# A change to a kernel

A Trainium2 kernel in Tile. Each change is traced through the code before it is run; then its result is given, and at the end why.

## The inputs

From the reference program:

~~~python
kernel_name = 'mk_conv_seq_d2_conv_nhwc128_c3e75e'
~~~

The reference program's inputs, by name, type and shape:

~~~text
x: float32 [8, 128, 128, 128]
L0_conv_w_qkv: float32 [128, 384]
L0_conv_w_out: float32 [128, 128]
L0_conv_b_out: float32 [128]
L0_conv_gamma: float32 [128]
L0_conv_beta: float32 [128]
L1_conv_Win: float32 [128, 512]
L1_conv_conv_w: float32 [256, 1, 3, 3]
L1_conv_conv_b: float32 [256]
L1_conv_Wxproj: float32 [256, 10]
L1_conv_dt_weight: float32 [4, 256, 8]
L1_conv_A_log: float32 [1024, 1]
L1_conv_D_param: float32 [1024]
L1_conv_dt_bias: float32 [1024]
L1_conv_gamma: float32 [256]
L1_conv_beta: float32 [256]
L1_conv_Wout: float32 [256, 128]
~~~

## The kernel

This version passes the check below. Lines that stand in the diff are not repeated here, as marked.

~~~python
from contextlib import ExitStack
import concourse.bass as bass
import concourse.tile as tile
from concourse import mybir
# ... lines 5 to 10 stand in the diff
PSUM = bass.MemoryType.PSUM
DRAM = bass.MemoryType.DRAM
P = 128
B = 8
H = W = 128
L = H * W
NH, HD = 4, 32
NC2 = 2
R = 8
K = 4
GW = 4
GN = GW * H
NG = W // GW
CH = 1024
CW = CH // H
NCH = L // CH
# ... lines 27 to 38 stand in the diff
            if 0 <= t - lag < n:
                stage(t - lag)
# ... lines 41 to 47 stand in the diff
    wp = ctx.enter_context(tc.tile_pool(name="l0w", bufs=3))
    sm = ctx.enter_context(tc.tile_pool(name="l0s", bufs=4))
    ps = ctx.enter_context(tc.tile_pool(name="l0p", bufs=7, space=PSUM))
    psc = ctx.enter_context(tc.tile_pool(name="l0pc", bufs=1, space=PSUM))
    ident = const.tile([P, P], F32, name="ident")
    make_identity(nc, ident)
    ones = const.tile([P, P], F32, name="ones")
    nc.vector.memset(ones, 1.0)
    half = const.tile([P, GW], F32, name="half")
# ... lines 57 to 62 stand in the diff
    for i in range(GW):
        nc.sync.dma_start(bb[:, i, :], b_out.to_broadcast([P, P]))
    gb = const.tile([P, 2], F32, name="gb")
    nc.sync.dma_start(gb[:, 0:1], gamma)
    nc.sync.dma_start(gb[:, 1:2], beta)
    mean = const.tile([P, 2], F32, name="mean")
    nc.vector.tensor_reduce(mean[:, 0:1], wo, AX.X, ALU.add)
    nc.vector.tensor_reduce(mean[:, 1:2], bb[:, 0, :], AX.X, ALU.add)
    nc.vector.tensor_scalar(mean, mean, 1.0 / P, None, ALU.mult)
    nc.vector.tensor_scalar(wo, wo, mean[:, 0:1], None, ALU.subtract)
    nc.vector.tensor_scalar(bb, bb, mean[:, 1:2], None, ALU.subtract)
    vts, ctxs = [], []
    for i in range(3):
        vt = const.tile([P, GW, P + 1], F32, name=f"vt{i}")
        nc.vector.memset(vt[:, :, P : P + 1], 1.0)
        vts.append(vt)
    for i in range(2):
        cn = const.tile([P, P], F32, name=f"ctxn{i}")
        nc.vector.memset(cn, 0.0)
        ctxs.append(cn)
    def load(b):
        x = xp.tile([P, W, H], F32, name="x")
        for i in range(8):
# ... lines 86 to 98 stand in the diff
        nc.vector.tensor_scalar(dg, ident, m, None, ALU.mult)
        pm = ps.tile([P, P], F32, name="pm", tag="ps")
        nc.tensor.matmul(pm, ones, dg, start=True, stop=True)
        mb = sm.tile([P, 1, P], F32, name="mb", bufs=2)
        nc.scalar.copy(mb[:, 0, :], pm)
        return mb
    def context(b, x, mb):
        pc = psc.tile([P, P + 1], F32, name="pc")
        eks = {}
        def project(g):
            xg = x[:, g * GW : (g + 1) * GW, :]
            pk = ps.tile([P, GW, P], F32, name="pkT", tag="ps")
            nc.tensor.matmul(pk, wq[:, P : 2 * P], xg, start=True, stop=True)
            pv = ps.tile([P, GW, P], F32, name="pvT", tag="ps")
            nc.tensor.matmul(pv, wq[:, 2 * P : 3 * P], xg, start=True, stop=True)
            eks[g] = ek = wp.tile([P, GW, P], F32, name="ek")
            nc.vector.tensor_tensor(ek, pk, mb.to_broadcast([P, GW, P]), ALU.subtract)
            nc.scalar.copy(vts[g % 3][:, :, 0:P], pv)
            nc.scalar.activation(ek, ek, AF.Exp)
        def add(g):
            ek = eks.pop(g)
            for i in range(GW):
                nc.tensor.matmul(
                    pc, ek[:, i, :], vts[g % 3][:, i, :],
                    start=(g == 0 and i == 0), stop=(g == NG - 1 and i == GW - 1),
                )
        pipeline(NG, deepest_first(project, add))
        rs = sm.tile([P, 1], F32, name="rs")
        nc.vector.reciprocal(rs, pc[:, P : P + 1])
        cn = ctxs[b % 2]
        for h in range(NH):
            s = slice(HD * h, HD * h + HD)
# ... lines 131 to 137 stand in the diff
            qm = sm.tile([P, GW * NH, 1], F32, name="qm")
            nc.vector.tensor_reduce(qm, pq, AX.X, ALU.max)
            qs[g] = q = wp.tile([P, GW * NH, HD], F32, name="q", bufs=4)
            nc.vector.tensor_tensor(q, pq, qm.to_broadcast([P, GW * NH, HD]), ALU.subtract)
            nc.scalar.activation(q, q, AF.Exp)
        def normalize(g):
            q = qs[g]
            t = sm.tile([P, GW * NH, 1], F32, name="qs")
            nc.vector.tensor_reduce(t, q, AX.X, ALU.add)
            nc.vector.reciprocal(t, t)
            nc.gpsimd.tensor_tensor(q, q, t.to_broadcast([P, GW * NH, HD]), ALU.mult)
        def through_wo(g):
            q = qs.pop(g).rearrange("p (w n) d -> p w (n d)", w=GW)
            pg = ps.tile([P, GW, P], F32, name="pg", tag="ps")
            for i in range(GW):
                nc.tensor.matmul(pg[:, i, :], q[:, i, :], wo, start=True, stop=True)
            gs[g] = gt = wp.tile([P, GW, P], F32, name="gt")
            nc.scalar.copy(gt, pg)
        def through_context(g):
            po = ps.tile([P, GW, P], F32, name="po", tag="ps")
            nc.tensor.matmul(po, cn, gs.pop(g), start=True, stop=True)
            os[g] = o = wp.tile([P, GW, P], F32, name="o", bufs=5)
            nc.vector.tensor_tensor(o, po, bb, ALU.add)
            vs[g] = sq = wp.tile([P, GW, P], F32, name="sq")
            nc.scalar.activation(sq, o, AF.Square)
        def variance(g):
            var = sm.tile([P, GW], F32, name="var")
            nc.vector.tensor_reduce(var, vs[g], AX.X, ALU.add)
            nc.gpsimd.tensor_scalar(var, var, 1.0 / P, EPS0, ALU.mult, ALU.add)
            vs[g] = rstd = sm.tile([P, GW, 1], F32, name="rstd")
            nc.gpsimd.tensor_tensor(rstd[:, :, 0], var, half, ALU.pow)
        def scale(g):
            o = os[g]
            nc.vector.tensor_tensor(o, o, vs.pop(g).to_broadcast([P, GW, P]), ALU.mult)
        def finish(g):
            o = os.pop(g)
# ... lines 174 to 200 stand in the diff
    io = ctx.enter_context(tc.tile_pool(name="l1i", bufs=2))
    wp = ctx.enter_context(tc.tile_pool(name="l1w", bufs=6))
    ps = ctx.enter_context(tc.tile_pool(name="l1p", bufs=4, space=PSUM))
    ident = const.tile([P, P], F32, name="ident1")
# ... lines 205 to 210 stand in the diff
    nc.sync.dma_start(cw, conv_w.rearrange("(c p) t -> p c t", p=P))
    cb = const.tile([P, NC2], F32, name="cb")
# ... lines 213 to 218 stand in the diff
        nc.gpsimd.memset(xb, 0.0)
        xbs.append(xb)
        xd = const.tile([P, CH], F32, name=f"xd{i}")
        nc.gpsimd.memset(xd, 0.0)
# ... lines 223 to 246 stand in the diff
            x1s[g] = t = io.tile([P, CH], F32, name="x1t", bufs=1)
            nc.sync.dma_start(t, x1[b][:, g * CH : g * CH + CH])
        def project(g):
            x = x1s.pop(g)
            xb = xbs[g % 2]
            for c in range(NC2):
                px = ps.tile([P, CW, H], F32, name="pxb", tag="ps")
                for hf in range(2):
                    nc.tensor.matmul(
                        px[:, hf * 4 : hf * 4 + 4, :], wi[:, c * P : c * P + P],
                        x[:, hf * 512 : hf * 512 + 512], start=True, stop=True,
                    )
                nc.scalar.copy(xb[:, c, 1 : CW + 1, 1 : H + 1], px)
            inner = slice(1, H + 1)
            if g == 0:
                nc.gpsimd.memset(xb[:, :, 0, :], 0.0)
            else:
                old = xbs[(g - 1) % 2]
                nc.scalar.copy(old[:, :, CW + 1, inner], xb[:, :, 1, inner])
# ... lines 266 to 281 stand in the diff
            accs[g] = []
            for c in range(NC2):
                acc = wp.tile([P, CW, H], F32, name="acc", tag="w")
                nc.scalar.activation(acc, at(g, c, 0, 0), AF.Copy, scale=cw[:, c, 4:5])
                for dh in (-1, 0, 1):
                    t = 3 * (dh + 1)
                    tap = io.tile([P, CW, H], F32, name="tap", bufs=3)
                    nc.scalar.activation(tap, at(g, c, -1, dh), AF.Copy, scale=cw[:, c, t : t + 1])
                    nc.gpsimd.tensor_tensor(acc, acc, tap, ALU.add)
                accs[g].append(acc)
        def conv_next(g):
            for c, acc in enumerate(accs[g]):
                for dw, dh in ((0, -1), (0, 1), (1, -1), (1, 0), (1, 1)):
                    t = 3 * (dh + 1) + dw + 1
                    nc.vector.scalar_tensor_tensor(
                        acc, at(g, c, dw, dh), cw[:, c, t : t + 1], acc, ALU.mult, ALU.add
                    )
        def finish(g):
# ... lines 300 to 310 stand in the diff
                nc.sync.dma_start(ubs[b, NAT, c][:, g * CH : g * CH + CH], ub)
        pipeline(
            NCH,
            [
                (0, load), (2, conv_back), (3, finish), (5, by_b),
# ... lines 316 to 562 stand in the diff
    "L0_conv_gamma", "L0_conv_beta", "L1_conv_conv_b", "L1_conv_A_log", "L1_conv_D_param",
    "L1_conv_gamma", "L1_conv_beta",
)
def _laid_out(name, v):
    if name == "x":
        return v.transpose(0, 3, 2, 1)
    if name == "L1_conv_dt_weight":
        return v.transpose(0, 2, 1)
    if name == "L1_conv_conv_w":
        return v.reshape(v.shape[0], 9)
    if name in _ROWS:
        return v.reshape(1, -1)
    if name in _COLUMNS:
        return v.reshape(-1, 1)
    return v
def kernel(**inputs):
    import numpy as np
    import concourse.bacc as bacc
    from concourse.bass_utils import run_bass_kernel_spmd
    nc = bacc.Bacc("TRN2", target_bir_lowering=False, num_devices=1)
    arrays, args = {}, {}
    for name, v in inputs.items():
        v = np.ascontiguousarray(_laid_out(name, np.asarray(v)))
        arrays[f"in_{name}"] = v
        args[name] = nc.dram_tensor(f"in_{name}", v.shape, mybir.dt.from_np(v.dtype), kind="ExternalInput").ap()
    out = nc.dram_tensor("out_0", (B, H, W, P), F32, kind="ExternalOutput").ap()
    with tile.TileContext(nc) as tc:
        tile_kernel(tc, args, out)
    r = run_bass_kernel_spmd(nc, [arrays], core_ids=[0])
    return r.results[0]["out_0"]
~~~

## The check

Each version is built for the chip and then run in the instruction-level simulator with its race detector on. The run must end, and the outputs must be finite and agree with the reference within bounds. A version can fail by a data race, a semaphore race, a deadlock, NaN or inf, wrong values, a read of memory that it has not written, or a refusal by the build. The simulator fills memory that was never written with NaN and refuses most reads of bytes that still belong to an earlier tile. Tile gives a tile its slot at its first write; tiles of one tag take their slots in the order in which the code first writes them, while other ready work may be reordered; a deadlock over slots is found when the kernel is built.

## Change 1, to the kernel above

~~~diff
--- before.py
+++ after.py
@@ -5,6 +5,7 @@
 from concourse.masks import make_identity
 from concourse._compat import with_exitstack
 F32 = mybir.dt.float32
+BF16 = mybir.dt.bfloat16
 AF = mybir.ActivationFunctionType
 ALU = mybir.AluOpType
 AX = mybir.AxisListType
@@ -27,12 +28,11 @@
 EPS0 = 1e-3
 EPS1 = 1e-5
 NAT, TURN = 0, 1
-def load_exp_ln_tables(nc):
-    nc.scalar.add_instruction(
-        mybir.InstLoadActFuncSet(
-            name=nc.get_next_instruction_name(), act_func_set_id=6, engine=mybir.EngineType.Activation
-        )
-    )
+def split3(nc, parts, x):
+    for j in range(3):
+        nc.vector.tensor_copy(parts[j], x)
+        if j < 2:
+            nc.vector.tensor_tensor(x, x, parts[j], ALU.subtract)
 def pipeline(n, stages):
     for t in range(n + max(lag for lag, _ in stages)):
         for lag, stage in stages:
@@ -41,7 +41,7 @@
 def deepest_first(*stages):
     return [(i, s) for i, s in reversed(list(enumerate(stages)))]
 @with_exitstack
-def layer0(ctx: ExitStack, tc, xT, w_qkv, w_out, b_out, gamma, beta, x1):
+def layer0(ctx: ExitStack, tc, xT, w_qkv, w_out, b_out, gamma, beta, win, x1, zs):
     nc = tc.nc
     const = ctx.enter_context(tc.tile_pool(name="l0c", bufs=1))
     xp = ctx.enter_context(tc.tile_pool(name="l0x", bufs=2))
@@ -57,6 +57,8 @@
     nc.vector.memset(half, -0.5)
     wq = const.tile([P, 3 * P], F32, name="wq")
     nc.sync.dma_start(wq, w_qkv)
+    wz = const.tile([P, NC2 * P], F32, name="wz")
+    nc.sync.dma_start(wz, win[:, NC2 * P :])
     wo = const.tile([P, P], F32, name="wo")
     nc.sync.dma_start(wo, w_out)
     bb = const.tile([P, GW, P], F32, name="bb")
@@ -86,13 +88,26 @@
             s = slice(16 * i, 16 * i + 16)
             nc.sync.dma_start(x[:, s, :], xT[b, :, s, :])
         return x
-    def row_max(x):
+    def gate(b, x, g):
+        v = x.rearrange("p w h -> p h w") if b % K >= 2 else x
+        z = wp.tile([P, NC2, GW, P], F32, name="z", bufs=2)
+        for c in range(NC2):
+            pz = ps.tile([P, GW, P], F32, name="pz", tag="ps")
+            nc.tensor.matmul(
+                pz, wz[:, c * P : c * P + P], v[:, g * GW : (g + 1) * GW, :], start=True, stop=True
+            )
+            nc.scalar.activation(z[:, c], pz, AF.Silu)
+        dst = zs[b].rearrange("c p l -> p c l")[:, :, g * GN : g * GN + GN]
+        nc.sync.dma_start(dst, z.rearrange("p c w h -> p c (w h)"))
+    def row_max(x, gate_of):
         mx = sm.tile([P, NG], F32, name="mx", bufs=2)
         for g in range(NG):
             pk = ps.tile([P, GW, P], F32, name="pk", tag="ps")
             for i in range(GW):
                 nc.tensor.matmul(pk[:, i, :], x[:, g * GW + i, :], wq[:, P : 2 * P], start=True, stop=True)
             nc.vector.tensor_reduce(mx[:, g : g + 1], pk, AX.XY, ALU.max)
+            if gate_of:
+                gate(*gate_of, g)
         m = sm.tile([P, 1], F32, name="m")
         nc.vector.tensor_reduce(m, mx, AX.X, ALU.max)
         dg = sm.tile([P, P], F32, name="dg", bufs=2)
@@ -131,7 +146,7 @@
             nc.vector.tensor_scalar(cn[s, s], pc[s, s], rs[s, :], HD**-0.5, ALU.mult, ALU.mult)
         return cn
     def attend(b, x, cn):
-        qs, gs, os, vs, xs = {}, {}, {}, {}, {}
+        qs, gs, os, vs = {}, {}, {}, {}
         def query(g):
             pq = ps.tile([P, GW * NH, HD], F32, name="pq", tag="ps")
             nc.tensor.matmul(pq, wq[:, 0:P], x[:, g * GW : (g + 1) * GW, :], start=True, stop=True)
@@ -174,27 +189,28 @@
             pt = ps.tile([P, GW, P], F32, name="pt", tag="ps")
             for i in range(GW):
                 nc.tensor.transpose(pt[:, i, :], o[:, i, :], ident)
-            if g % 2 == 0:
-                xs[g // 2] = wp.tile([P, 2, GW, P], F32, name="x1t")
-            y = xs[g // 2][:, g % 2]
+            y = wp.tile([P, GW, P], F32, name="x1t")
             nc.scalar.activation(y, pt, AF.Identity, bias=gb[:, 1:2], scale=gb[:, 0:1])
-            nc.gpsimd.tensor_tensor(y, y, x[:, g * GW : (g + 1) * GW, :], ALU.add)
+            xg = x[:, g * GW : (g + 1) * GW, :]
+            nc.gpsimd.tensor_tensor(xg, y, xg, ALU.add)
             if g % 2 == 1:
-                t = xs.pop(g // 2).rearrange("p a w h -> p (a w h)")
+                t = x[:, (g - 1) * GW : (g + 1) * GW, :].rearrange("p w h -> p (w h)")
                 nc.sync.dma_start(x1[b][:, (g - 1) * GN : (g + 1) * GN], t)
         pipeline(
             NG,
             deepest_first(query, normalize, through_wo, through_context, variance, scale, finish),
         )
-    x = load(0)
+    x, before = load(0), None
     for b in range(B):
+        mb = row_max(x, before)
         nxt = load(b + 1) if b + 1 < B else None
-        mb = row_max(x)
         cn = context(b, x, mb)
         attend(b, x, cn)
-        x = nxt
+        x, before = nxt, (b, x)
+    for g in range(NG):
+        gate(*before, g)
 @with_exitstack
-def layer1_front(ctx: ExitStack, tc, x1, win, conv_w, conv_b, wxp, us, ubs, xds, zs):
+def layer1_front(ctx: ExitStack, tc, x1, win, conv_w, conv_b, wxp, d_par, ubs, xds, xps, gs):
     nc = tc.nc
     const = ctx.enter_context(tc.tile_pool(name="l1c", bufs=1))
     big = ctx.enter_context(tc.tile_pool(name="l1b", bufs=1))
@@ -205,6 +221,8 @@
     make_identity(nc, ident)
     bsel = const.tile([P, P], F32, name="bsel")
     nc.vector.tensor_copy(bsel, ident[:, R : R + 1].to_broadcast([P, P]))
+    one3 = const.tile([3, P], BF16, name="one3")
+    nc.vector.memset(one3, 1.0)
     wi = const.tile([P, 4 * P], F32, name="wi")
     nc.sync.dma_start(wi, win)
     cw = const.tile([P, NC2, 9], F32, name="cw")
@@ -213,6 +231,8 @@
     nc.sync.dma_start(cb, conv_b.rearrange("(c p) o -> p (c o)", p=P))
     wx = const.tile([P, NC2, R + 2], F32, name="wx")
     nc.sync.dma_start(wx, wxp.rearrange("(c p) r -> p c r", p=P))
+    sd = const.tile([P, K, NC2], F32, name="sd")
+    nc.sync.dma_start(sd, d_par.rearrange("(k c p) o -> p k (c o)", p=P, c=NC2))
     xbs, xdt = [], []
     for i in range(2):
         xb = const.tile([P, NC2, CW + 2, H + 2], F32, name=f"xb{i}")
@@ -223,24 +243,6 @@
         xdt.append(xd)
     ures = big.tile([P, NC2, L], F32, name="ures")
     uturn = ures.rearrange("p c (w h) -> p c h w", h=H)
-    def rows(b, order, i, u):
-        px = ps.tile([P, CH], F32, name="px", tag="ps")
-        for hf in range(2):
-            for c in range(NC2):
-                nc.tensor.matmul(
-                    px[0 : R + 2, hf * 512 : hf * 512 + 512], wx[:, c, :], u(c, hf),
-                    start=(c == 0), stop=(c == NC2 - 1),
-                )
-        xd = xdt[i % 2]
-        nc.scalar.copy(xd[0 : R + 2, :], px[0 : R + 2, :])
-        nc.sync.dma_start(xds[b, order, :, i * CH : i * CH + CH], xd[0 : R + 2, :])
-        return xd
-    def spread(xd):
-        pb = ps.tile([P, CH], F32, name="pb", tag="ps")
-        for hf in range(2):
-            s = slice(hf * 512, hf * 512 + 512)
-            nc.tensor.matmul(pb[:, s], bsel, xd[:, s], start=True, stop=True)
-        return pb
     def natural(b):
         x1s, xd, accs = {}, {}, {}
         def load(g):
@@ -266,16 +268,6 @@
                 nc.scalar.copy(xb[:, :, 0, inner], old[:, :, CW, inner])
             if g == NCH - 1:
                 nc.gpsimd.memset(xb[:, :, CW + 1, :], 0.0)
-            for c in range(NC2):
-                pz = ps.tile([P, CH], F32, name="pz", tag="ps")
-                for hf in range(2):
-                    s = slice(hf * 512, hf * 512 + 512)
-                    nc.tensor.matmul(
-                        pz[:, s], wi[:, (2 + c) * P : (3 + c) * P], x[:, s], start=True, stop=True
-                    )
-                    z = io.tile([P, 512], F32, name="z")
-                    nc.scalar.activation(z, pz[:, s], AF.Silu)
-                    nc.sync.dma_start(zs[b, c][:, g * CH + hf * 512 : g * CH + hf * 512 + 512], z)
         def at(g, c, dw, dh):
             return xbs[g % 2][:, c, 1 + dw : 1 + dw + CW, 1 + dh : 1 + dh + H]
         def conv_back(g):
@@ -300,11 +292,22 @@
             for c, acc in enumerate(accs.pop(g)):
                 u = ures[:, c, g * CH : g * CH + CH]
                 nc.scalar.activation(u, acc.rearrange("p w h -> p (w h)"), AF.Silu, bias=cb[:, c : c + 1])
-                nc.sync.dma_start(us[b, NAT, c][:, g * CH : g * CH + CH], u)
         def by_rows(g):
-            xd[g] = rows(b, NAT, g, lambda c, hf: ures[:, c, g * CH + hf * 512 : g * CH + hf * 512 + 512])
+            px = ps.tile([P, CH], F32, name="px", tag="ps")
+            for hf in range(2):
+                s = slice(hf * 512, hf * 512 + 512)
+                for c in range(NC2):
+                    u = ures[:, c, g * CH + hf * 512 : g * CH + hf * 512 + 512]
+                    nc.tensor.matmul(px[0 : R + 2, s], wx[:, c, :], u, start=(c == 0), stop=(c == NC2 - 1))
+            xd[g] = t = xdt[g % 2]
+            nc.scalar.copy(t[0 : R + 2, :], px[0 : R + 2, :])
+            nc.sync.dma_start(xds[b][:, g * CH : g * CH + CH], t[0 : R + 2, :])
         def by_b(g):
-            pb = spread(xd.pop(g))
+            t = xd.pop(g)
+            pb = ps.tile([P, CH], F32, name="pb", tag="ps")
+            for hf in range(2):
+                s = slice(hf * 512, hf * 512 + 512)
+                nc.tensor.matmul(pb[:, s], bsel, t[:, s], start=True, stop=True)
             for c in range(NC2):
                 ub = wp.tile([P, CH], F32, name="ub", tag="w")
                 nc.vector.tensor_tensor(ub, ures[:, c, g * CH : g * CH + CH], pb, ALU.mult)
@@ -316,247 +319,347 @@
                 (1, project), (4, by_rows), (2, conv_next),
             ],
         )
+    def split(b):
+        half = (R + 2) // 2
+        for i in range(2):
+            r = slice(i * half, i * half + half)
+            x = wp.tile([P, half, H], F32, name="xw", tag="w")
+            nc.sync.dma_start(x, xds[b].rearrange("r (w h) -> w r h", h=H)[:, r, :])
+            pt = ps.tile([P, half, P], F32, name="ptx", tag="ps")
+            for j in range(half):
+                nc.tensor.transpose(pt[:, j, :], x[:, j, :], ident)
+            y = wp.tile([P, half, W], F32, name="xh", tag="w")
+            nc.scalar.copy(y, pt)
+            for order, v in ((TURN, y), (NAT, x)):
+                q = io.tile([P, 3, half, P], BF16, name="parts", tag="tap", bufs=3)
+                split3(nc, [q[:, j] for j in range(3)], v)
+                dst = xps[b, order].rearrange("j r (a e) -> a j r e", e=P)
+                for j in range(3):
+                    nc.sync.dma_start(dst[:, j, r, :], q[:, j])
     def turned(b):
-        xd = {}
-        def part(i, c, hf=None):
-            if hf is None:
-                return uturn[:, c, i * CW : i * CW + CW, :]
-            return uturn[:, c, i * CW + hf * 4 : i * CW + hf * 4 + 4, :]
-        def by_rows(i):
-            xd[i] = rows(b, TURN, i, lambda c, hf: part(i, c, hf))
+        g, s = b % 2, b // 2
+        def uf(c, i):
+            m = NCH - 1 - i if s % 2 == 1 else i
+            if s >= 2:
+                v = uturn[:, c, m * CW : m * CW + CW, :]
+            else:
+                v = ures[:, c, m * CH : m * CH + CH].rearrange("p (a b) -> p a b", b=H)
+            return v[:, ::-1, ::-1] if s % 2 == 1 else v
+        def sums(i):
             for c in range(NC2):
-                ut = wp.tile([P, CW, W], F32, name="ut", tag="w")
-                (nc.scalar.copy if c else nc.vector.tensor_copy)(ut, part(i, c))
-                nc.sync.dma_start(us[b, TURN, c][:, i * CH : i * CH + CH], ut.rearrange("p h w -> p (h w)"))
+                t = wp.tile([P, CW, H], F32, name="g", tag="w")
+                d = sd[:, s, c : c + 1]
+                dst = gs[g, c][:, i * CH : i * CH + CH].rearrange("p (a b) -> p a b", b=H)
+                if s == 0:
+                    nc.scalar.activation(t, uf(c, i), AF.Copy, scale=d)
+                else:
+                    nc.sync.dma_start(t, dst)
+                    nc.vector.scalar_tensor_tensor(t, uf(c, i), d, t, ALU.mult, ALU.add)
+                nc.sync.dma_start(dst, t)
         def by_b(i):
-            pb = spread(xd.pop(i))
+            br = io.tile([3, CH], BF16, name="br", tag="z")
+            nc.sync.dma_start(br, xps[b, TURN, :, R, i * CH : i * CH + CH])
+            pb = ps.tile([P, CW, W], F32, name="pbt", tag="ps")
+            for hf in range(2):
+                nc.tensor.matmul(
+                    pb[:, hf * 4 : hf * 4 + 4, :], one3, br[:, hf * 512 : hf * 512 + 512],
+                    start=True, stop=True,
+                )
             for c in range(NC2):
                 ub = wp.tile([P, CW, W], F32, name="ubt", tag="w")
-                nc.vector.tensor_tensor(ub, part(i, c), pb.rearrange("p (h w) -> p h w", w=W), ALU.mult)
+                nc.vector.tensor_tensor(ub, uturn[:, c, i * CW : i * CW + CW, :], pb, ALU.mult)
                 nc.sync.dma_start(ubs[b, TURN, c][:, i * CH : i * CH + CH], ub.rearrange("p h w -> p (h w)"))
-        pipeline(NCH, deepest_first(by_rows, by_b))
+        split(b)
+        for i in range(NCH):
+            sums(i)
+        for i in range(NCH):
+            by_b(i)
     for b in range(B):
         natural(b)
         turned(b)
 @with_exitstack
-def layer1_scan(ctx: ExitStack, tc, us, ubs, xds, zs, dtw, dtb, a_log, d_par, gamma, beta, w_out, out):
+def layer1_scan(ctx: ExitStack, tc, ubs, xps, zs, gs, dtw, dtb, a_log, gamma, beta, w_out, out):
     nc = tc.nc
     const = ctx.enter_context(tc.tile_pool(name="l2c", bufs=1))
     big = ctx.enter_context(tc.tile_pool(name="l2b", bufs=1))
     wp = ctx.enter_context(tc.tile_pool(name="l2w", bufs=3))
-    op = ctx.enter_context(tc.tile_pool(name="l2o", bufs=1))
     sm = ctx.enter_context(tc.tile_pool(name="l2s", bufs=4))
-    pd = ctx.enter_context(tc.tile_pool(name="l2pd", bufs=2, space=PSUM))
-    pe = ctx.enter_context(tc.tile_pool(name="l2pe", bufs=2, space=PSUM))
+    px = ctx.enter_context(tc.tile_pool(name="l2px", bufs=3, space=PSUM))
+    pe = ctx.enter_context(tc.tile_pool(name="l2pe", bufs=1, space=PSUM))
+    dram = ctx.enter_context(tc.tile_pool(name="l2d", bufs=1, space=DRAM))
     tc.strict_bb_all_engine_barrier()
-    load_exp_ln_tables(nc)
     sa = const.tile([P, K, NC2], F32, name="sa")
     nc.sync.dma_start(sa, a_log.rearrange("(k c p) o -> p k (c o)", p=P, c=NC2))
     nc.scalar.activation(sa, sa, AF.Exp)
     nc.vector.tensor_scalar(sa, sa, -1.0, None, ALU.mult)
-    sd = const.tile([P, K, NC2], F32, name="sd")
-    nc.sync.dma_start(sd, d_par.rearrange("(k c p) o -> p k (c o)", p=P, c=NC2))
+    D2 = 2 * P
+    wparts = dram.tile([3, R, K, D2], BF16, name="wparts")
+    bparts = dram.tile([3, K, D2], BF16, name="bparts")
+    for dst, src, rows in ((wparts, dtw.rearrange("k r d -> r k d"), R), (bparts, dtb.rearrange("o (k d) -> o k d", d=D2), 1)):
+        x = wp.tile([rows, K, D2], F32, name="w32", tag="sp", bufs=5)
+        nc.sync.dma_start(x, src)
+        q = wp.tile([rows, 3, K, D2], BF16, name="w16", tag="ub", bufs=4)
+        split3(nc, [q[:, j] for j in range(3)], x)
+        for j in range(3):
+            if rows == 1:
+                nc.sync.dma_start(dst[j : j + 1], q[:, j])
+            else:
+                nc.sync.dma_start(dst[j], q[:, j])
+    NR = 9 * R
     half = const.tile([P, GW], F32, name="half2")
     nc.vector.memset(half, -0.5)
     rws, dws = [], []
+    for i in range(3):
+        t = const.tile([P, CH], BF16, name=f"rows{i}")
+        nc.gpsimd.memset(t, 0.0)
+        nc.gpsimd.memset(t[64:96, :], 1.0)
+        rws.append(t)
     for i in range(2):
-        t = const.tile([P, CH], F32, name=f"rows{i}")
-        nc.gpsimd.memset(t, 0.0)
-        nc.gpsimd.memset(t[0 : R + 1, :], 1.0)
-        rws.append(t)
-        t = const.tile([P, 2 * P], F32, name=f"dtw{i}")
+        t = const.tile([P, D2], BF16, name=f"dtw{i}")
         nc.gpsimd.memset(t, 0.0)
         dws.append(t)
+    csel = const.tile([P, P], BF16, name="csel")
+    nc.gpsimd.memset(csel, 0.0)
+    nc.gpsimd.memset(csel[96:99, :], 1.0)
     wg = const.tile([P, NC2, P], F32, name="wg")
     nc.sync.dma_start(wg, w_out.rearrange("(c p) m -> p c m", p=P))
     gb = const.tile([P, 2, NC2], F32, name="gb2")
     nc.sync.dma_start(gb[:, 0, :], gamma.rearrange("(c p) o -> p (c o)", p=P))
     nc.sync.dma_start(gb[:, 1, :], beta.rearrange("(c p) o -> p (c o)", p=P))
-    pb = pe.tile([P, P], F32, name="pbw", tag="pm")
+    mean = const.tile([P, 1], F32, name="mean2")
+    nc.vector.memset(mean, 1.0 / (NC2 * P))
+    means = wp.tile([P, P], F32, name="means", tag="sq", bufs=1)
+    nc.vector.memset(means, 1.0 / (NC2 * P))
+    pb = pe.tile([P, P], F32, name="pbw", tag="pt")
     for c in range(NC2):
-        bt = sm.tile([P, P], F32, name="bt", bufs=1)
+        bt = wp.tile([P, P], F32, name="bt", tag="z", bufs=3)
         nc.vector.tensor_copy(bt, gb[:, 1, c : c + 1].to_broadcast([P, P]))
         nc.tensor.matmul(pb, bt, wg[:, c, :], start=(c == 0), stop=(c == NC2 - 1))
     bw = const.tile([P, P], F32, name="bw")
     nc.vector.tensor_copy(bw, pb)
     for c in range(NC2):
         nc.vector.tensor_scalar(wg[:, c, :], wg[:, c, :], gb[:, 0, c : c + 1], None, ALU.mult)
-    mean = const.tile([P, P], F32, name="mean2")
-    nc.vector.memset(mean, 1.0 / (NC2 * P))
+    pb = pe.tile([P, P], F32, name="pbm", tag="pt")
+    for c in range(NC2):
+        nc.tensor.matmul(pb, means, wg[:, c, :], start=(c == 0), stop=(c == NC2 - 1))
+    for c in range(NC2):
+        nc.vector.tensor_tensor(wg[:, c, :], wg[:, c, :], pb, ALU.subtract)
     y = big.tile([P, NC2, L], F32, name="y")
     yturn = y.rearrange("p c (w h) -> p c h w", h=H)
-    n_dw = 0
     class Slot:
-        def __init__(self, o, s, first):
-            nonlocal n_dw
-            self.o, self.s, self.first = o, s, first
+        def __init__(self, n, o, s):
+            self.o, self.s = o, s
             self.b, self.k = o // 4 + 2 * s, o % 4
             self.back = self.k % 2 == 1
             self.order = NAT if self.k >= 2 else TURN
             self.dt_image, dt_dir = 2 * self.k + self.b // 4, self.b % 4
             self.dt_order = NAT if dt_dir >= 2 else TURN
             self.dt_turned_back = self.back != (dt_dir % 2 == 1)
-            self.y_turned_back = self.back != (s % 2 == 1)
-            self.y_order = NAT if s >= 2 else TURN
-            self.dw = dws[n_dw % 2]
-            n_dw += 1
-            self.state = [None, None]
+            self.y_turned = (self.order == TURN) != (s >= 2)
+            self.y_back = s % 2 == 1
+            self.dw = dws[n % 2]
         def weights(self):
-            nc.sync.dma_start(self.dw[0:R, :], dtw[self.k])
-            nc.sync.dma_start(self.dw[R : R + 1, :], dtb[:, self.s * 2 * P : (self.s + 1) * 2 * P])
+            w = self.dw
+            for i in range(3):
+                for j in range(3):
+                    at = 24 * j + 8 * i
+                    nc.sync.dma_start(w[at : at + R, :], wparts[j, :, self.k, :])
+            nc.sync.dma_start(w[NR : NR + 3, :], bparts[:, self.s, :])
         def at(self, i):
             return NCH - 1 - i if self.back else i
-        def y_at(self, c, i):
-            m = self.at(i)
-            if self.y_turned_back:
-                m = NCH - 1 - m
-            if self.y_order == NAT:
-                v = y[:, c, m * CH : m * CH + CH].rearrange("p (a b) -> p a b", b=H)
+        def y_at(self, i, hf):
+            m = 2 * self.at(i) + hf
+            if self.y_back:
+                m = 2 * NCH - 1 - m
+            if self.y_turned:
+                v = yturn[:, :, m * GW : m * GW + GW, :]
             else:
-                v = yturn[:, c, m * CW : m * CW + CW, :]
-            return v[:, ::-1, ::-1] if self.y_turned_back else v
+                v = y[:, :, m * GN : m * GN + GN].rearrange("p c (a b) -> p c a b", b=H)
+            return v[:, :, ::-1, ::-1] if self.y_back else v
     units = []
     for o in range(B):
-        slots = [2, 0, 1, 3] if o % 2 == 0 else [3, 0, 1, 2]
-        for n, s in enumerate(slots):
-            sl = Slot(o, s, n == 0)
-            units += [(sl, i, c) for i in range(NCH) for c in range(NC2)]
-    ut, ubt, sp, da, xs, cs, pds = {}, {}, {}, {}, {}, {}, {}
+        for s in ([3, 0, 1, 2] if o % 4 < 2 else [1, 2, 3, 0]):
+            sl = Slot(len(units) // NCH, o, s)
+            units += [(sl, i) for i in range(NCH)]
+    ubt, sp, da, st = {}, {}, {}, {}
+    def fill_y(o, m):
+        nc.sync.dma_start(y[:, :, m * CH : m * CH + CH], gs[o // 4].rearrange("c p l -> p c l")[:, :, m * CH : m * CH + CH])
     def load(n):
-        sl, i, c = units[n]
+        sl, i = units[n]
         m = sl.at(i)
-        if c == 0:
-            if i == 0:
-                sl.weights()
-            rw = rws[(n // 2) % 2]
-            md = NCH - 1 - m if sl.dt_turned_back else m
-            nc.sync.dma_start(rw[0:R, :], xds[sl.dt_image, sl.dt_order, 0:R, md * CH : md * CH + CH])
-            cs[n // 2] = cm = wp.tile([P, CH], F32, name="cm", tag="c", bufs=2)
-            row = xds[sl.b, sl.order, R + 1 : R + 2, m * CH : m * CH + CH]
-            nc.sync.dma_start(cm, row.to_broadcast([P, CH]))
-        ut[n] = wp.tile([P, CH], F32, name="ut", tag="u", bufs=4)
-        nc.sync.dma_start(ut[n], us[sl.b, sl.order, c][:, m * CH : m * CH + CH])
-        ubt[n] = wp.tile([P, CH], F32, name="ubt", tag="ub", bufs=4)
-        nc.sync.dma_start(ubt[n], ubs[sl.b, sl.order, c][:, m * CH : m * CH + CH])
-    def delta(n):
-        sl, i, c = units[n]
-        rw = rws[(n // 2) % 2]
-        pds[n] = p = pd.tile([P, CH], F32, name="pd")
+        if i == 0:
+            sl.weights()
+        rw = rws[n % 3]
+        md = NCH - 1 - m if sl.dt_turned_back else m
+        for j in range(3):
+            src = xps[sl.dt_image, sl.dt_order, :, 0:R, md * CH : md * CH + CH]
+            for q in range(3):
+                nc.sync.dma_start(rw[24 * j + 8 * q : 24 * j + 8 * q + 8, :], src[q])
+        nc.sync.dma_start(rw[96:99, :], xps[sl.b, sl.order, :, R + 1, m * CH : m * CH + CH])
+        ubt[n] = wp.tile([P, NC2, CH], F32, name="ubt", tag="ub", bufs=4)
+        nc.sync.dma_start(ubt[n], ubs[sl.b, sl.order].rearrange("c p l -> p c l")[:, :, m * CH : m * CH + CH])
+    def delta(n, c):
+        sl, i = units[n]
+        rw = rws[n % 3]
+        da[n, c] = p = px.tile([P, CH], F32, name="px")
         for hf in range(2):
             if sl.dt_turned_back:
                 src = rw[:, (1 - hf) * 512 : (1 - hf) * 512 + 512][:, ::-1]
             else:
                 src = rw[:, hf * 512 : hf * 512 + 512]
             nc.tensor.matmul(p[:, hf * 512 : hf * 512 + 512], sl.dw[:, c * P : c * P + P], src, start=True, stop=True)
-        sp[n] = t = wp.tile([P, CH], F32, name="sp", tag="sp")
-        nc.scalar.activation(t, p, AF.Abs)
-        nc.scalar.activation(t, t, AF.Exp, scale=-1.0)
-        nc.scalar.activation(t, t, AF.Ln, bias=1.0)
-    def decay(n):
-        sl, i, c = units[n]
-        t = sp[n]
-        nc.vector.scalar_tensor_tensor(t, pds.pop(n), 0.0, t, ALU.max, ALU.add)
-        da[n] = d = wp.tile([P, CH], F32, name="da", tag="da")
-        nc.scalar.activation(d, t, AF.Exp, scale=sa[:, sl.s, c : c + 1])
-        nc.gpsimd.tensor_tensor(ubt[n], ubt[n], t, ALU.mult)
-    def scan(n):
-        sl, i, c = units[n]
-        x, e = da.pop(n), ubt.pop(n)
-        start = 0.0 if i == 0 else sl.state[c]
+        sp[n, c] = t = wp.tile([P, CH], F32, name="sp", tag="sp", bufs=5)
+        nc.scalar.activation(t, p, AF.Softplus)
+    def decay(n, c):
+        sl, i = units[n]
+        nc.scalar.activation(da[n, c], sp.pop((n, c)), AF.Exp, scale=sa[:, sl.s, c : c + 1])
+    def weigh(n, c):
+        nc.gpsimd.tensor_tensor(ubt[n][:, c, :], ubt[n][:, c, :], sp[n, c], ALU.mult)
+    def scan(n, c):
+        sl, i = units[n]
+        x, e = da.pop((n, c)), ubt[n][:, c, :]
+        start = 0.0 if i == 0 else st[n - 1][:, c : c + 1]
         if sl.back:
-            nc.vector.tensor_tensor_scan(x[:, ::-1], x[:, ::-1], e[:, ::-1], start, ALU.mult, ALU.add)
+            nc.vector.tensor_tensor_scan(e[:, ::-1], x[:, ::-1], e[:, ::-1], start, ALU.mult, ALU.add)
         else:
-            nc.vector.tensor_tensor_scan(x, x, e, start, ALU.mult, ALU.add)
-        xs[n] = x
-    def emit(n):
-        sl, i, c = units[n]
-        x, t, u = xs.pop(n), sp.pop(n), ut.pop(n)
+            nc.vector.tensor_tensor_scan(e, x, e, start, ALU.mult, ALU.add)
+    def state(n):
+        sl, i = units[n]
+        st.pop(n - 1, None)
         if i < NCH - 1:
-            sl.state[c] = st = sm.tile([P, 1], F32, name="state")
-            nc.scalar.copy(st, x[:, 0:1] if sl.back else x[:, CH - 1 : CH])
-        nc.vector.tensor_tensor(t, x, cs[n // 2], ALU.mult)
-        d = sd[:, sl.s, c : c + 1]
-        t3, u3 = (v.rearrange("p (a b) -> p a b", b=H) for v in (t, u))
-        if sl.first:
-            nc.vector.scalar_tensor_tensor(sl.y_at(c, i), u3, d, t3, ALU.mult, ALU.add)
-        else:
-            nc.vector.scalar_tensor_tensor(t, u, d, t, ALU.mult, ALU.add)
-            nc.gpsimd.tensor_tensor(sl.y_at(c, i), sl.y_at(c, i), t3, ALU.add)
-    pms, pos = {}, {}
+            st[n] = t = sm.tile([P, NC2], F32, name="state")
+            nc.vector.tensor_copy(t, ubt[n][:, :, 0 if sl.back else CH - 1])
+    cps = {}
+    def spread(n, hf):
+        cps[n, hf] = p = pe.tile([P, 1, GN], F32, name="pc")
+        nc.tensor.matmul(p[:, 0, :], csel, rws[n % 3][:, hf * 512 : hf * 512 + 512], start=True, stop=True)
+    def emit(n, hf):
+        h = ubt[n][:, :, hf * 512 : hf * 512 + 512]
+        nc.vector.tensor_tensor(h, h, cps.pop((n, hf)).to_broadcast([P, NC2, GN]), ALU.mult)
+    def add(n, hf):
+        sl, i = units[n]
+        h = ubt[n][:, :, hf * 512 : hf * 512 + 512].rearrange("p c (a b) -> p c a b", b=H)
+        v = sl.y_at(i, hf)
+        for c in range(NC2):
+            nc.gpsimd.tensor_tensor(v[:, c], v[:, c], h[:, c], ALU.add)
+        if hf == 1:
+            ubt.pop(n)
+    zt, sqs, rst = {}, {}, {}
+    def fetch(o, m):
+        zt[m] = z = wp.tile([P, NC2, GN], F32, name="z", bufs=3)
+        mz = 2 * NCH - 1 - m if o % 2 == 1 else m
+        nc.sync.dma_start(z, zs[o].rearrange("c p l -> p c l")[:, :, mz * GN : mz * GN + GN])
     def gate(o, m):
+        z = zt[m]
         ym = y[:, :, m * GN : m * GN + GN]
-        z = wp.tile([P, NC2, GN], F32, name="z", tag="u", bufs=4)
-        nc.sync.dma_start(z, zs[o].rearrange("c p l -> p c l")[:, :, m * GN : m * GN + GN])
-        nc.vector.tensor_tensor(ym, ym, z, ALU.mult)
-        pms[m] = pm = pe.tile([P, 1, GN], F32, name="pm")
-        for c in range(NC2):
-            nc.tensor.matmul(pm[:, 0, :], mean, ym[:, c, :], start=(c == 0), stop=(c == NC2 - 1))
-    def centre(o, m):
-        ym = y[:, :, m * GN : m * GN + GN]
-        pm = pms[m]
-        nc.vector.tensor_tensor(ym, ym, pm.to_broadcast([P, NC2, GN]), ALU.subtract)
-        sq = wp.tile([P, NC2, GN], F32, name="sq", tag="ub", bufs=4)
-        nc.scalar.activation(sq, ym, AF.Square)
-        pos[m] = po = pe.tile([P, GW, P], F32, name="po")
+        if o % 2 == 1:
+            ym = ym[:, :, ::-1]
+        nc.vector.tensor_tensor(z, ym, z, ALU.mult)
+        sqs[m] = sq = wp.tile([P, NC2, GN], F32, name="sq", bufs=1)
+        nc.scalar.activation(sq, z, AF.Square)
+        last = m % 2 == (0 if (o % 4) in (1, 3) else 1)
+        if last and o + 1 < B:
+            fill_y(o + 1, m // 2)
+    def moments(o, m):
+        z, sq = zt[m], sqs.pop(m)
+        pm = pe.tile([P, GW, 2], F32, name="pm", tag="pt")
+        for w in range(GW):
+            s = slice(w * H, w * H + H)
+            for j, v in ((0, z), (1, sq)):
+                for c in range(NC2):
+                    nc.tensor.matmul(pm[:, w, j : j + 1], v[:, c, s], mean, start=(c == 0), stop=(c == NC2 - 1))
+        mv = sm.tile([P, GW, 2], F32, name="mv")
+        nc.vector.tensor_copy(mv, pm)
+        rst[m] = rstd = sm.tile([P, GW], F32, name="rstd")
+        nc.vector.tensor_tensor(rstd, mv[:, :, 0], mv[:, :, 0], ALU.mult)
+        nc.vector.tensor_tensor(rstd, mv[:, :, 1], rstd, ALU.subtract)
+        nc.vector.tensor_scalar(rstd, rstd, 0.0, EPS1, ALU.max, ALU.add)
+        nc.gpsimd.tensor_tensor(rstd, rstd, half, ALU.pow)
+    def project(o, m):
+        z = zt.pop(m)
+        po = pe.tile([P, GW, P], F32, name="po", tag="pt")
         for w in range(GW):
             s = slice(w * H, w * H + H)
             for c in range(NC2):
-                nc.tensor.matmul(po[:, w, :], ym[:, c, s], wg[:, c, :], start=(c == 0), stop=(c == NC2 - 1))
-        for w in range(GW):
-            s = slice(w * H, w * H + H)
-            for c in range(NC2):
-                nc.tensor.matmul(pm[:, 0, w : w + 1], sq[:, c, s], mean[:, 0:1], start=(c == 0), stop=(c == NC2 - 1))
-    def project(o, m):
-        rstd = sm.tile([P, GW], F32, name="rstd")
-        nc.vector.tensor_scalar(rstd, pms.pop(m)[:, 0, 0:GW], EPS1, None, ALU.add)
-        nc.gpsimd.tensor_tensor(rstd, rstd, half, ALU.pow)
-        po = pos.pop(m)
-        r = op.tile([P, GW, P], F32, name="r")
+                nc.tensor.matmul(po[:, w, :], z[:, c, s], wg[:, c, :], start=(c == 0), stop=(c == NC2 - 1))
+        rstd = rst.pop(m)
+        r = wp.tile([P, GW, P], F32, name="r", bufs=1)
         for w in range(GW):
             nc.vector.scalar_tensor_tensor(r[:, w, :], po[:, w, :], rstd[:, w : w + 1], bw, ALU.mult, ALU.add)
-        nc.sync.dma_start(out[o][:, m * GW : m * GW + GW, :], r)
+        mz = 2 * NCH - 1 - m if o % 2 == 1 else m
+        s = slice(mz * GW, mz * GW + GW)
+        dst = out[o].rearrange("a e c -> e a c") if o % 4 >= 2 else out[o]
+        nc.sync.dma_start(dst[:, s, :], r)
     after = {}
-    per = NCH * NC2
     for o in range(B):
-        last = (o * K + K - 1) * per
+        last = 2 * (o * K + K - 1) * NCH
         for j in range(2 * NCH):
-            m = 2 * NCH - 1 - j if o % 2 == 0 else j
-            for n, stage in enumerate((gate, centre, project)):
-                after.setdefault(last + 4 + 7 * j // 4 + n, []).append((stage, o, m))
-    n_units = len(units)
-    for t in range(n_units + 80):
-        for stage, o, m in reversed(after.pop(t - 3, [])):
+            m = 2 * NCH - 1 - j if o % 2 == 1 else j
+            for lag, stage in ((-2, fetch), (0, gate), (1, moments), (2, project)):
+                after.setdefault(last + 5 + 7 * j // 4 + lag, []).append((stage, o, m))
+    def tail(t):
+        for stage, o, m in reversed(after.pop(t, [])):
             stage(o, m)
-        if 0 <= t - 3 < n_units:
-            scan(t - 3)
-        if 0 <= t - 2 < n_units:
-            decay(t - 2)
-        if 0 <= t - 3 < n_units:
-            emit(t - 3)
-        if 0 <= t - 1 < n_units:
-            delta(t - 1)
-        if t < n_units:
-            load(t)
-    assert not after
+    for m in range(NCH):
+        fill_y(0, NCH - 1 - m)
+    N = len(units)
+    load(0)
+    load(1)
+    for c in range(NC2):
+        delta(0, c)
+    for c in range(NC2):
+        weigh(0, c)
+    for n in range(N + 20):
+        if n + 2 < N:
+            load(n + 2)
+        tail(2 * n)
+        if n < N:
+            for c in range(NC2):
+                decay(n, c)
+        if n + 1 < N:
+            delta(n + 1, 0)
+        if n < N:
+            scan(n, 0)
+        if n + 1 < N:
+            delta(n + 1, 1)
+        if 1 <= n <= N:
+            add(n - 1, 0)
+            emit(n - 1, 1)
+        if n < N:
+            spread(n, 0)
+            scan(n, 1)
+            state(n)
+        if n + 1 < N:
+            weigh(n + 1, 0)
+        if 1 <= n <= N:
+            add(n - 1, 1)
+        tail(2 * n + 1)
+        if n + 1 < N:
+            weigh(n + 1, 1)
+        if n < N:
+            emit(n, 0)
+            spread(n, 1)
+    assert not after and not ubt and not zt
 @with_exitstack
 def tile_kernel(ctx: ExitStack, tc, a, out):
     dram = ctx.enter_context(tc.tile_pool(name="dram", bufs=1, space=DRAM))
     x1 = dram.tile([B, P, L], F32, name="x1")
-    us = dram.tile([B, 2, NC2, P, L], F32, name="us")
     ubs = dram.tile([B, 2, NC2, P, L], F32, name="ubs")
-    xds = dram.tile([B, 2, R + 2, L], F32, name="xds")
+    xds = dram.tile([B, R + 2, L], F32, name="xds")
+    xps = dram.tile([B, 2, 3, R + 2, L], BF16, name="xps")
     zs = dram.tile([B, NC2, P, L], F32, name="zs")
+    gs = dram.tile([2, NC2, P, L], F32, name="gs")
     layer0(
         tc, a["x"], a["L0_conv_w_qkv"], a["L0_conv_w_out"], a["L0_conv_b_out"],
-        a["L0_conv_gamma"], a["L0_conv_beta"], x1,
+        a["L0_conv_gamma"], a["L0_conv_beta"], a["L1_conv_Win"], x1, zs,
     )
     layer1_front(
         tc, x1, a["L1_conv_Win"], a["L1_conv_conv_w"], a["L1_conv_conv_b"], a["L1_conv_Wxproj"],
-        us, ubs, xds, zs,
+        a["L1_conv_D_param"], ubs, xds, xps, gs,
     )
     layer1_scan(
-        tc, us, ubs, xds, zs, a["L1_conv_dt_weight"], a["L1_conv_dt_bias"], a["L1_conv_A_log"],
-        a["L1_conv_D_param"], a["L1_conv_gamma"], a["L1_conv_beta"], a["L1_conv_Wout"], out,
+        tc, ubs, xps, zs, gs, a["L1_conv_dt_weight"], a["L1_conv_dt_bias"], a["L1_conv_A_log"],
+        a["L1_conv_gamma"], a["L1_conv_beta"], a["L1_conv_Wout"], out,
     )
 _ROWS = ("L0_conv_b_out", "L1_conv_dt_bias")
 _COLUMNS = (
~~~

### Trace

1. The hunks, in order.
 - Helpers: `BF16`; `load_exp_ln_tables` goes and `split3` comes.
 - `layer0`: `wz`; `gate` (tag `z`, 2 bufs; PSUM tag `ps`); `row_max(x, gate_of)`; `x1` is now formed inside `x`; loads are reordered.
 - `layer1_front`: z and `us` go; `one3`, `sd`, `split` (tags `w`, `tap`, `ps`), `sums` into `gs`, and `by_b` from `xps` come.
 - `layer1_scan`: bf16 rows and weights, `px` 3 bufs, `pe` tags `pt` and `pc`, decay in PSUM, scan in `ubt`, `fill_y`, and a new tail.
 - `tile_kernel`: DRAM tiles `xps` and `gs`, smaller `xds`, new arguments.

2. PSUM.
 - `layer0` has 7+1 = 8 banks. `layer1_front` has 4 slots of 2 banks; `ptx` is [P,5,128] fp32 = 2560 B, and transpose j=4 starts at byte 2048, exactly the next bank.
 - The scan has `px` 3×2 = 6, plus `pt` 1 and `pc` 1, which is 8.

3. SBUF of the scan, in bytes.
 - y 131072, `sp` 5×4096 = 20480, `ub` 4×8192 = 32768, `sq` 4096, `z` 12288, `r` 2048: 202752.
 - rows 6144, dtw 1024, csel 256, wg 1024, bw 512: 211712. Small tiles padded to 32 B: four constants 128, `sm` three tags × 4 × 32 = 384. Total 212224.
 - About 208 KiB (about 212,800) is usable, so about 600 remain. The old version sums the same way to 211840, 384 less. It fits, narrowly.
 - `layer1_front` comes to about 208700 and `layer0` to about 198000.

4. `layer0` in place. Can `tensor_tensor(xg, y, xg)` spoil x before a reader?
 - `query(g)` is the last reader of the old group g, six stages before `finish(g)`; `context` and `row_max` precede `attend`.
 - For b=1, `row_max(x1, (0, x0))` issues the gates on x0, then `load(2)` takes x0's slot. Gate reads and the x1 store precede that write, so its wait can be met. The last image is gated after the loop.

5. The z layout. For b%4≥2, `v` is [p,h,w], so `zs` holds h*128+w.
 - In the scan k=o%4. Old y was turned iff s<2. New `y_turned = (order == TURN) != (s >= 2)` agrees for k<2 and is the transpose for k≥2. The output view `"a e c -> e a c"` puts partition w, column h, at out[h,w], which matches.
 - Old reversal was back != (s odd), new is s odd, so y is reversed when o is odd. `ym[:, :, ::-1]` with `mz = 31-m` undoes it, and the store uses `mz`.

6. Is `gs` the right initial y?
 - Slot s of o reads image o//4+2s; `turned(b)` has g=b%2, s=b//2, the same pairing.
 - For k=0, s<2: yturn[p]=u_turn[p], natural u. For s≥2, turned u. For k=2, s<2: natural; s≥2: yturn gets natural u, again turned. `uf` gives this, reversed for odd s.
 - s=0 writes `gs` for b=0,1; b=2..7 load and add. Every byte has a writer first.

7. `split`.
 - x is [w,5,h]; its transpose y is [h,5,w], going to TURN, and x goes to NAT. `split3` destroys x only after the transposes read it, and y is handled first. `parts` is 3840 B in a 4096 B `tap` slot.
 - Rows 0..4 and 5..9 cover R+2 = 10. `by_b` reads row R, and `one3` sums three parts with K=3.

8. The dt product.
 - `rw[24j+8q]` holds data part q, and `dw[24j+8i]` holds weight part j, giving all nine products on rows 0..71.
 - Rows 72..74 are ones against `bparts`; rows 75..95 are ones against zero. C sits at 96..98 against zero in dw and ones in `csel`. Everything else was memset, so no unwritten bytes enter the matmul.
 - `load(n+2)` overwrites `rws[(n-1)%3]`, last read by `spread(n-1,1)` in the previous step.

9. Slots in the scan loop.
 - `px`: (n,0), (n,1), then `delta(n+1,0)` is the third; `delta(n+1,1)` comes after `scan(n,0)` frees one.
 - `sp`: at most 4 of 5. `weigh(n+1,c)` runs before `decay(n+1,c)` pops the key.
 - `ub`: `load(n+2)` needs n-2, whose `add(n-2,1)` was in step n-1. `pc`: `emit(n-1,1)`, `spread(n,0)`, `emit(n,0)`, `spread(n,1)` alternate.
 - The scan takes one PSUM input, as the Trainium skill's PSUM page requires of VectorE, and writes `e` at the indices it reads. `state(n)` copies the end column before `emit(n,0)` multiplies by C.

10. Tail. Gate time is last+5+7j//4, offsets 0,1,3,5,7,8,10.
 - Unit i's second add precedes `tail(last+2i+3)`; group 2i is gated at 5+3.5i or later. Fine at i=0 and i=15.
 - Chunk i is refilled by about 6.75+3.5i (59 at i=15), and the next o first adds at 34+2i (64). Direction: o=0 gates upward, and o=1 starts with s=3, back, upward from chunk 0; o=2 starts downward after o=1 gates downward.
 - The last key is 992+5+54+2 = 1053; the loop reaches 1063, so the asserts hold.

11. Does `sq` with one buffer deadlock? With offsets 0 and 1, `reversed` issues `gate(1)` before `moments(0)`.
 - Square(1) waits for sq(0), released by the matmuls of `moments(0)`. Those need only z(0), sq(0) and the `pt` slot, none of which depends on Square(1). No cycle, since other ready work may pass.
 - `z`: T(j)-T(j-3) is at least 5, so project(j-3) at T+2 precedes the fetch at T(j)-2.

12. The norm. wg is scaled by gamma, then its column mean over 256 rows is subtracted, so z·wg' equals the centred product. Variance is E[z²]−μ², clamped at 0 before eps. The `pm` groups in one bank run one after another, each complete before the next `start`.

13. `AF.Softplus` replaces Abs, Exp and Ln. The Trainium skill's ScalarE page says the back end puts a table load before each activation that needs one, so the removed manual load leaves no gap. The skill does not say whether a Softplus table ships; no printed line decides this.

14. No fault was found. The riskiest new access is the refill of y under the next image's adds, closed by the `last` test in `gate` and offsets 59 against 64. Left over are the margin of about 600 bytes and Softplus. The forecast is a pass.

Verdict before the run: it passes the check (chance of passing: 71 in 100).

### Result

The version passed the check. It also gave the right result on a Trainium2 chip.

## Why change 1 passed

A near version deadlocked:

~~~text
DeadlockException: Deadlock detected!
Tile pm_29941 (needed by I-29942, InstMatmult from kernel.py::568) is waiting for a slot of tag 'pt' of pool 'l2pe' (bufs=1); all of that tag's slots are held by pm_29917.
Tile sq_29896 (needed by I-29897, InstActivation from kernel.py::557) is waiting for a slot of tag 'sq' (without tag= or offset=, a tile's tag is its name) of pool 'l2w' (bufs=1); all of that tag's slots are held by sq_29893.
Tile z_29866 (needed by I-29867, InstDMACopy from kernel.py::549) is waiting for a slot of tag 'z' (without tag= or offset=, a tile's tag is its name) of pool 'l2w' (bufs=2); all of that tag's slots are held by z_29822, z_29824.
[cut]
~~~

From that version to this one (the hunks that bear on the fault; 2 others are left out):

~~~diff
--- before.py
+++ after.py
@@ -427,9 +427,11 @@
     nc.sync.dma_start(gb[:, 0, :], gamma.rearrange("(c p) o -> p (c o)", p=P))
     nc.sync.dma_start(gb[:, 1, :], beta.rearrange("(c p) o -> p (c o)", p=P))
-    mean = const.tile([P, P], F32, name="mean2")
+    mean = const.tile([P, 1], F32, name="mean2")
     nc.vector.memset(mean, 1.0 / (NC2 * P))
+    means = wp.tile([P, P], F32, name="means", tag="sq", bufs=1)
+    nc.vector.memset(means, 1.0 / (NC2 * P))
     pb = pe.tile([P, P], F32, name="pbw", tag="pt")
     for c in range(NC2):
-        bt = sm.tile([P, P], F32, name="bt", bufs=1)
+        bt = wp.tile([P, P], F32, name="bt", tag="z", bufs=3)
         nc.vector.tensor_copy(bt, gb[:, 1, c : c + 1].to_broadcast([P, P]))
         nc.tensor.matmul(pb, bt, wg[:, c, :], start=(c == 0), stop=(c == NC2 - 1))
@@ -545,5 +547,5 @@
     zt, sqs, rst = {}, {}, {}
     def fetch(o, m):
-        zt[m] = z = wp.tile([P, NC2, GN], F32, name="z", bufs=2)
+        zt[m] = z = wp.tile([P, NC2, GN], F32, name="z", bufs=3)
         mz = 2 * NCH - 1 - m if o % 2 == 1 else m
         nc.sync.dma_start(z, zs[o].rearrange("c p l -> p c l")[:, :, mz * GN : mz * GN + GN])
@@ -591,9 +593,12 @@
     after = {}
     for o in range(B):
-        last = (o * K + K - 1) * NCH
+        last = 2 * (o * K + K - 1) * NCH
         for j in range(2 * NCH):
             m = 2 * NCH - 1 - j if o % 2 == 1 else j
-            for lag, stage in enumerate((fetch, gate, moments, project)):
-                after.setdefault(last + 2 + 7 * j // 8 + lag, []).append((stage, o, m))
+            for lag, stage in ((-2, fetch), (0, gate), (1, moments), (2, project)):
+                after.setdefault(last + 5 + 7 * j // 4 + lag, []).append((stage, o, m))
+    def tail(t):
+        for stage, o, m in reversed(after.pop(t, [])):
+            stage(o, m)
     for m in range(NCH):
         fill_y(0, NCH - 1 - m)
@@ -605,11 +610,8 @@
     for c in range(NC2):
         weigh(0, c)
-    for n in range(N + 24):
+    for n in range(N + 20):
         if n + 2 < N:
             load(n + 2)
-        tail = after.pop(n, [])
-        for stage, o, m in reversed(tail):
-            if stage is not gate:
-                stage(o, m)
+        tail(2 * n)
         if n < N:
             for c in range(NC2):
@@ -632,7 +634,5 @@
         if 1 <= n <= N:
             add(n - 1, 1)
-        for stage, o, m in tail:
-            if stage is gate:
-                stage(o, m)
+        tail(2 * n + 1)
         if n + 1 < N:
             weigh(n + 1, 1)
~~~

The tail could most easily have broken over `sq` (`bufs=1`) and the single `pt` slot. In the near version `7 * j // 8` is 0 for both j=0 and j=1. Both gates run in one trip, so the second `sq` waits for the first, which is freed only by `moments(0)`. In the next trip `reversed(tail)` issues `moments(1)` before `moments(0)`. The first matmuls of `moments(1)` read only `z`, so its `pm` takes the `pt` slot and then needs the second `sq`. `moments(0)` needs that slot: a cycle. This fits the message: `pm_29941` waits on `pm_29917`, and `sq_29896` on `sq_29893`. Which `pm` is which j is likely, not printed. The `z_29866` line is likely a consequence.

Here `last + 5 + 7 * j // 4 + lag`, with `tail(2 * n)` and `tail(2 * n + 1)`, gives offsets 0, 1, 3, 5, so no two groups share a key for one stage. At offset 1 the order is `fetch`, `gate(1)`, `moments(0)`. `moments(0)` needs nothing of `gate(1)`, and `moments(1)` comes one key later. The rule is the stated one: tiles of one tag take slots in code order.

`bufs=3` for `z` adds 4096 B. Shrinking `mean` and moving `bt` keep the total at 212224 B of about 212,800; otherwise it would be 213216.

The trace in hindsight. The forecast was right. Step 11 decided it: `moments(0)` needs only z(0), sq(0) and the `pt` slot, and the offsets keep it ahead of `moments(1)`. The step did not say that `moments` issued in reverse, after gates issued in order, would deadlock if two groups shared a key.

Step 3 is false in "`layer0` to about 198000": the tiles sum to 199104 B, still under about 212,800. Its scan total of 212224 and old total of 211840 hold on recount.

Step 10 is slightly off in "group 2i is gated at 5+3.5i or later": `7 * j // 4` rounds down, so for odd i the gate is half a key earlier (8 at i=1, not 8.5). That is still after the bound 2i+3, so its conclusion stands.

Step 13 left open whether a Softplus table exists; the right chip result settles that. The result also settles the margin of about 600 B.

To carry over. When pipelined stages with single-buffer tags are scheduled by a rounded formula, list the keys of the first few groups. If two groups share a key and are issued in reverse, check whether the later one takes a shared slot while waiting for a tile that only the earlier one frees.
